# A change to a kernel

A Trainium2 kernel in raw Bass. Each change is traced through the code before it is run; then its result is given, and at the end why.

## The inputs

From the reference program:

~~~python
kernel_name = 'mk_prb_d1_jaxref_r8_d8fdde'
_drawn_inputs = setup_inputs
def setup_inputs(seed: int=0):
    np.random.seed(seed)
    _w = jnp.asarray
    def _L0_attn_setup():
        import jax, jax.numpy as jnp
        import numpy as np
        FEATS = 128
        HEAD = 16
        HEAD_DIM = FEATS // HEAD
        EPS = 1e-12
        def _l2norm(t):
            n = jnp.sqrt(jnp.sum(t * t, axis=-1, keepdims=True))
            return t / jnp.maximum(n, EPS)
        key = jax.random.key(seed)
        ks = jax.random.split(key, 10)
        s = 0.02
        inp = {'x': jax.random.normal(ks[0], (4, 256, FEATS), dtype=jnp.float32), 'Wq': jax.random.normal(ks[1], (FEATS, FEATS), dtype=jnp.float32) * s, 'bq': jnp.zeros((FEATS,), dtype=jnp.float32), 'Wk': jax.random.normal(ks[2], (FEATS, FEATS), dtype=jnp.float32) * s, 'bk': jnp.zeros((FEATS,), dtype=jnp.float32), 'Wv': jax.random.normal(ks[3], (FEATS, FEATS), dtype=jnp.float32) * s, 'bv': jnp.zeros((FEATS,), dtype=jnp.float32), 'Wo': jax.random.normal(ks[4], (FEATS, FEATS), dtype=jnp.float32) * s, 'bo': jnp.zeros((FEATS,), dtype=jnp.float32), 'm': jnp.full((HEAD,), 0.5, dtype=jnp.float32)}
        return inp
    _L0_attn_in = _L0_attn_setup()
    def _L0_ffn_setup():
        import jax, jax.numpy as jnp
        import numpy as np
        D_MODEL = 128
        HIDDEN = 512
        N_EXPERTS = 8
        TOP_K = 2
        key = jax.random.key(seed)
        k_x, k_r, k_w1, k_w2 = jax.random.split(key, 4)
        x = jax.random.normal(k_x, (2, 128, D_MODEL), dtype=jnp.float32)
        Wr = jax.random.normal(k_r, (D_MODEL, N_EXPERTS), dtype=jnp.float32) * 0.02
        W1 = jax.random.normal(k_w1, (N_EXPERTS, D_MODEL, HIDDEN), dtype=jnp.float32) * 0.02
        W2 = jax.random.normal(k_w2, (N_EXPERTS, HIDDEN, D_MODEL), dtype=jnp.float32) * 0.02
        return {'x': x, 'Wr': Wr, 'W1': W1, 'W2': W2}
    _L0_ffn_in = _L0_ffn_setup()
    _d = {'L0_attn_x': _L0_attn_in['x'], 'L0_attn_Wq': _L0_attn_in['Wq'], 'L0_attn_bq': _L0_attn_in['bq'], 'L0_attn_Wk': _L0_attn_in['Wk'], 'L0_attn_bk': _L0_attn_in['bk'], 'L0_attn_Wv': _L0_attn_in['Wv'], 'L0_attn_bv': _L0_attn_in['bv'], 'L0_attn_Wo': _L0_attn_in['Wo'], 'L0_attn_bo': _L0_attn_in['bo'], 'L0_attn_m': _L0_attn_in['m'], 'L0_ffn_Wr': _L0_ffn_in['Wr'], 'L0_ffn_W1': _L0_ffn_in['W1'], 'L0_ffn_W2': _L0_ffn_in['W2']}
    _x0 = _d['L0_attn_x']
    _d['L0_attn_x'] = jax.random.normal(jax.random.fold_in(jax.random.key(seed), 1), (32, 256, 128), dtype=_x0.dtype)
    del _x0
    return _d
def setup_inputs(seed=0):
    import zlib
    import numpy as np
    out = dict(_drawn_inputs(seed))
    spreads = {'L0_attn_bq': (0.0, 0.642),
     'L0_attn_bk': (0.0, 0.312),
     'L0_attn_bv': (0.0, 0.311),
     'L0_attn_bo': (0.0, 0.1),
     'L0_attn_m': (0.5, 0.6)}
    factors = {'L0_attn_Wk': 3.613, 'L0_attn_Wv': 3.775}
    for name, (base, spread) in spreads.items():
        noise = np.random.default_rng([zlib.crc32(name.encode()), seed]).standard_normal(out[name].shape)
        drawn = base * np.exp(spread * noise) if base else spread * noise
        out[name] = jnp.asarray(drawn.astype(out[name].dtype))
    for name, factor in factors.items():
        out[name] = (out[name] * factor).astype(out[name].dtype)
    return out
~~~

## The kernel

This version passes the check below.

~~~python
from contextlib import ExitStack
import numpy as np
import concourse.bass as bass
from concourse import mybir
F32 = mybir.dt.float32
BF16 = mybir.dt.bfloat16
I32 = mybir.dt.int32
U32 = mybir.dt.uint32
ALU = mybir.AluOpType
ACT = mybir.ActivationFunctionType
AX = mybir.AxisListType
P = 128
NB, NT, F = 32, 256, 128
S = NT // P
TILES = NB * S
TOKENS = NB * NT
H, HD = 16, 8
E, HID = 8, 512
HC = HID // P
REGION = 8448
assert REGION >= TOKENS + P and REGION % 256 == 0
TOK, GAP = 2 * F, 2 * F + 1
ROW = 2 * F + 2
PAD_TOKEN = float(1 << 20)
FT = TOKENS // P + E
XCH = 4
U, U2 = 4, 8
def steps(eng, u, head, full, hi, body):
    assert head % u == 0 and (full - head) % u == 0
    for i in range(head):
        body(i, i % u)
    with eng.Fori(0, (full - head) // u) as v:
        for k in range(u):
            body(v * u + (head + k), k)
    for i in range(full, hi):
        body(i, i % u)
def wait(eng, sem, n):
    if not (isinstance(n, int) and n <= 0):
        eng.wait_ge(sem, n)
def fixed_first(eng, sem, n, *later):
    for value in later:
        if not isinstance(value, int):
            eng.compute_val(value)
    eng.wait_ge(sem, n)
def stage(u, i, r, lag, count, fn):
    if isinstance(i, int) and not 0 <= i - lag < count:
        return
    fn(i - lag, (r - lag) % u)
def block_kernel(nc, x, Wq, bq, Wk, bk, Wv, bv, Wo, bo, m, Wr, W1, W2, out):
    ctx = ExitStack()
    with ctx:
        def sb(name, shape, dt=F32):
            return ctx.enter_context(nc.sbuf_tensor(name, shape, dt))
        def sem(name):
            return ctx.enter_context(nc.semaphore(name))
        x_sb = sb("x_sb", [P, NB, S * F])
        w1_sb = sb("w1_sb", [P, E, HID])
        w2_sb = sb("w2_sb", [P, E, HC * F])
        wqk = sb("wqk", [P, 2 * F])
        wvr = sb("wvr", [P, F + E])
        wo = sb("wo", [P, F])
        ident = sb("ident", [P, P])
        head_scale = sb("head_scale", [P, F])
        tri = sb("tri", [P, P], BF16)
        ones = sb("ones", [P, P], BF16)
        region0 = sb("region0", [1, S, E], BF16)
        NBIAS = 2 * F + F + E + F
        bias3 = sb("bias3", [3, NBIAS])
        rest3 = sb("rest3", [3, 2, NBIAS])
        part3 = sb("part3", [3, 2, NBIAS], BF16)
        below = sb("below", [3, 2])
        bias_parts = sb("bias_parts", [3, NBIAS], BF16)
        out_bias2 = sb("out_bias2", [3, S, F], BF16)
        expert_no = sb("expert_no", [P, E])
        m_row = sb("m_row", [P, H])
        m_work = sb("m_work", [P, 4, H])
        rowi = sb("rowi", [P, 2], I32)
        coli = sb("coli", [P, 2, P], I32)
        rowf = sb("rowf", [P, 1])
        same_head = sb("same_head", [P, P])
        eps = sb("eps", [P, 1])
        tile_no = sb("tile_no", [P, 1])
        first_tile = sb("first_tile", [P, E])
        ones8 = sb("ones8", [P, E])
        rstd = sb("rstd", [P, TILES])
        shift = sb("shift", [P, TILES])
        info = sb("info", [P, TILES, 2])
        stats = sb("stats", [P, U, S, 6])
        meanvar = sb("meanvar", [P, U, S, 2])
        std = sb("std", [P, U * S])
        xn = sb("xn", [P, U, S * F])
        xnT = sb("xnT", [P, U, S * P])
        q_raw = sb("q_raw", [P, U, S * F])
        squares = sb("squares", [P, U, S * 2 * F])
        sumsq = sb("sumsq", [P, U, S * 2 * H])
        clamped = sb("clamped", [P, U, S * 2 * H])
        norm = sb("norm", [P, U, S * 2 * H])
        rnorm = sb("rnorm", [P, U, S, 2 * H])
        kn = sb("kn", [P, U, S * F])
        qn = sb("qn", [P, U, S * F])
        qnT = sb("qnT", [P, U, S * P])
        vr = sb("vr", [P, U, S, F + E])
        kvT = sb("kvT", [P, U, F])
        mat = sb("mat", [P, U, F])
        top8 = sb("top8", [P, U, S, E])
        topidx = sb("topidx", [P, U, S, E], U32)
        onehot = sb("onehot", [P, U, S, E], BF16)
        seen = sb("seen", [P, S, E], BF16)
        prefix1 = sb("prefix1", [P, U, S, E])
        place = sb("place", [P, U, S], I32)
        rows = sb("rows", [P, U, S, ROW])
        pad_rows = sb("pad_rows", [P, ROW])
        ends_i = sb("ends_i", [1, E], I32)
        up_i = sb("up_i", [P, 2, E], I32)
        tiles = sb("tiles", [P, 3, E])
        reached = sb("reached", [P, 2, E])
        entry = sb("entry", [P, 5])
        table = sb("table", [1, 2, P], I32)
        grows = sb("grows", [P, U2, ROW])
        token = sb("token", [P, U2, 1], I32)
        tanh_gap = sb("tanh_gap", [P, U2, 1])
        weight = sb("weight", [P, U2, 1])
        w1_now = sb("w1_now", [P, U2, HID])
        gT = sb("gT", [P, U2, P])
        hT = sb("hT", [P, U2, HID])
        orows = sb("orows", [P, U2, F])
        banks = [ctx.enter_context(nc.psum_tensor(f"bank{i}", [P, 512], F32)) for i in range(8)]
        turn_ps, vr_ps, kvT_ps, mat_ps, place_ps, o_ps = banks[0:6]
        qk_ps = banks[6:8]
        gT_ps, h_ps, y_ps = banks[0:2], banks[2:4], banks[4:6]
        rows_dram = nc.dram_tensor("rows_dram", (E * REGION + P, ROW), F32, kind="Internal").ap()
        x_loaded = [sem(f"x_loaded{c}") for c in range(NB // XCH)]
        w_loaded, bias_loaded, ffn_loaded = sem("w_loaded"), sem("bias_loaded"), sem("ffn_loaded")
        consts_pool, pool_chain = sem("consts_pool"), sem("pool_chain")
        dve_chain = sem("dve_chain")
        exp_m, sigmoid_m = sem("exp_m"), sem("sigmoid_m")
        bias_ready, scale_ready = sem("bias_ready"), sem("scale_ready")
        stats_ready, meanvar_ready, std_ready = sem("stats_ready"), sem("meanvar_ready"), sem("std_ready")
        rstd_ready, shift_ready = sem("rstd_ready"), sem("shift_ready")
        xn_ready = sem("xn_ready")
        xT_in_psum, xT_ready = sem("xT_in_psum"), sem("xT_ready")
        qk_in_psum, vr_in_psum = sem("qk_in_psum"), sem("vr_in_psum")
        q_ready, squares_ready, vr_ready = sem("q_ready"), sem("squares_ready"), sem("vr_ready")
        sumsq_ready, clamped_ready = sem("sumsq_ready"), sem("clamped_ready")
        norm_ready, rnorm_ready = sem("norm_ready"), sem("rnorm_ready")
        kn_ready, qn_ready = sem("kn_ready"), sem("qn_ready")
        qT_in_psum, qT_ready = sem("qT_in_psum"), sem("qT_ready")
        kvT_in_psum, kvT_ready = sem("kvT_in_psum"), sem("kvT_ready")
        mat_in_psum, mat_ready = sem("mat_in_psum"), sem("mat_ready")
        o_in_psum, sum_ready = sem("o_in_psum"), sem("sum_ready")
        top_ready, topidx_ready, gap_ready = sem("top_ready"), sem("topidx_ready"), sem("gap_ready")
        onehot_ready, seen_ready = sem("onehot_ready"), sem("seen_ready")
        prefix_in_psum, prefix1_ready, place_ready = sem("prefix_in_psum"), sem("prefix1_ready"), sem("place_ready")
        info_ready, rown_ready = sem("info_ready"), sem("rown_ready")
        scattered = [sem(f"scattered{r}") for r in range(U)]
        ends_in_psum, ends_ready = sem("ends_in_psum"), sem("ends_ready")
        entries_ready, table_in_psum, table_ready = sem("entries_ready"), sem("table_in_psum"), sem("table_ready")
        pads_written = sem("pads_written")
        g_loaded = [sem(f"g_loaded{r}") for r in range(U2)]
        token_ready, tanh_ready, weight_ready = sem("token_ready"), sem("tanh_ready"), sem("weight_ready")
        w1_staged = sem("w1_staged")
        gT_in_psum, gT_ready = sem("gT_in_psum"), sem("gT_ready")
        h_in_psum, hT_ready = sem("h_in_psum"), sem("hT_ready")
        y_in_psum, orows_ready = sem("y_in_psum"), sem("orows_ready")
        stored = [sem(f"stored{r}") for r in range(U2)]
        x_dram = x.rearrange("b (p s) f -> p b (s f)", s=S)
        out_rows = out.rearrange("b t f -> (b t) f")
        def heads(ap):
            return ap.rearrange("p (g d) -> p g d", d=HD)
        def one(ap):
            return ap.rearrange("p a f -> p (a f)")
        def after_round(eng, sems, c, r, per_use):
            u = len(sems)
            if not (isinstance(c, int) and c < u):
                eng.wait_ge(sems[r], (c - r) // u * per_use)
        HEAD1, END1 = 12, NB + 10
        HEAD2, END2 = 8, FT + 3
        ctx.enter_context(nc.allow_low_precision(reason="row numbers are integers below 2^24"))
        block = ctx.enter_context(nc.Block())
        @block.sync
        def _(sp):
            def load_x(c):
                b = slice(c * XCH, (c + 1) * XCH)
                sp.dma_start(x_sb[:, b, :], x_dram[:, b, :]).then_inc(x_loaded[c], 16)
            load_x(0)
            for dst, src in ((wvr[:, 0:F], Wv), (wvr[:, F:F + E], Wr), (wqk[:, 0:F], Wq), (wqk[:, F:2 * F], Wk),
                             (wo[:], Wo)):
                sp.dma_start(dst, src).then_inc(w_loaded, 16)
            for c in range(1, NB // XCH):
                load_x(c)
            sp.dma_start(w1_sb[:], W1.rearrange("e d h -> d e h")).then_inc(ffn_loaded, 16)
            sp.dma_start(w2_sb[:].rearrange("p e (c d) -> p e c d", c=HC),
                         W2.rearrange("e (c p) d -> p e c d", p=P)).then_inc(ffn_loaded, 16)
            sp.wait_ge(consts_pool, 1)
            sp.dma_start(rows_dram[E * REGION:E * REGION + P, :], pad_rows[:]).then_inc(pads_written, 16)
            sp.wait_ge(ends_ready, 1)
            ends = [sp.value_load(ends_i[0:1, e:e + 1], min_val=0, max_val=E * REGION) for e in range(E)]
            for end in ends:
                sp.dma_start(rows_dram[bass.ds(end, P), :], pad_rows[:]).then_inc(pads_written, 16)
            sp.wait_ge(table_ready, 1)
            for r in range(U):
                sp.wait_ge(scattered[r], 16 * S * (NB // U))
            sp.wait_ge(pads_written, 16 * (E + 1))
            def load_rows(j, r):
                wait(sp, orows_ready, j - U2 + 1)
                wait(sp, token_ready, j - U2 + 1)
                wait(sp, gT_in_psum, j - U2 + 1)
                row = sp.value_load(table[0:1, 1, bass.ds(j, 1)], min_val=0, max_val=E * REGION)
                sp.dma_start(grows[:, r, :], rows_dram[bass.ds(row, P), :]).then_inc(g_loaded[r], 16)
            steps(sp, U2, HEAD2, FT, FT, load_rows)
            for r in range(U2):
                sp.wait_ge(stored[r], 16 * (FT // U2))
        @block.gpsimd
        def _(pool):
            G = nc.gpsimd
            G.memset(pad_rows[:], 0.0).then_inc(pool_chain, 1)
            G.memset(ident[:], 0.0)
            G.memset(tri[:], 1.0)
            G.memset(ones[:], 1.0)
            G.memset(seen[:], 0.0)
            G.memset(eps[:], 1e-5)
            G.memset(ones8[:], 1.0)
            G.memset(below[:], -1.0).then_inc(pool_chain, 1)
            pool.wait_ge(pool_chain, 1)
            G.memset(pad_rows[:, TOK:TOK + 1], PAD_TOKEN).then_inc(consts_pool, 1)
            def iota(dst, pattern, lane):
                return G.iota(dst, pattern, base=0, channel_multiplier=lane, allow_small_or_imprecise_dtypes=True)
            iota(region0[0:1], [[0, S], [REGION, E]], 0)
            iota(expert_no[:], [[1, E]], 0)
            iota(tile_no[:], [[0, 1]], 1)
            iota(first_tile[:], [[REGION // P, E]], 0)
            iota(info[:, :, 0], [[NT, NB], [1, S]], S)
            iota(rowi[:, 0:1], [[0, 1]], 1)
            iota(coli[:, 0, :], [[1, P]], 0).then_inc(consts_pool, 1)
            pool.wait_ge(pool_chain, 2)
            G.affine_select(out=ident[:], in_=ident[:], compare_op=ALU.not_equal, fill=1.0, base=0,
                            pattern=[[-1, P]], channel_multiplier=1)
            G.affine_select(out=tri[:], in_=tri[:], compare_op=ALU.is_gt, fill=0.0, base=0,
                            pattern=[[1, P]], channel_multiplier=-1)
            G.affine_select(out=below[:], in_=below[:], compare_op=ALU.is_gt, fill=0.0, base=0,
                            pattern=[[-1, 2]], channel_multiplier=1).then_inc(consts_pool, 1)
            pool.wait_ge(consts_pool, 3)
            def scale_q(c, r):
                pool.wait_ge(rnorm_ready, c + 1)
                pool.wait_ge(q_ready, c + 1)
                wait(pool, qT_in_psum, c - U + 1)
                G.tensor_tensor(qn[:, r, :].rearrange("p (s g d) -> p s g d", s=S, d=HD),
                                q_raw[:, r, :].rearrange("p (s g d) -> p s g d", s=S, d=HD),
                                rnorm[:, r, :, 0:H].unsqueeze(3).broadcast_to([P, S, H, HD]),
                                ALU.mult).then_inc(qn_ready, 1)
            def logit_gap(c, r):
                pool.wait_ge(top_ready, c + 1)
                G.tensor_tensor(info[:, bass.ds(c * S, S), 1], top8[:, r, :, 0], top8[:, r, :, 1],
                                ALU.subtract).then_inc(gap_ready, 1)
            def copy_info(c, r):
                pool.wait_ge(gap_ready, c + 1)
                after_round(pool, scattered, c, r, 16 * S)
                G.tensor_copy(rows[:, r, :, TOK:ROW], info[:, bass.ds(c * S, S), :]).then_inc(info_ready, 1)
            def scatter(c, r):
                fixed_first(pool, consts_pool, 3, c + 1)
                pool.wait_ge(rown_ready, c + 1)
                pool.wait_ge(sum_ready, c + 1)
                pool.wait_ge(place_ready, c + 1)
                pool.wait_ge(info_ready, c + 1)
                for s in range(S):
                    G.indirect_dma_start(
                        rows_dram, bass.IndirectOffsetOnAxis(ap=place[:, r, s:s + 1], axis=0),
                        rows[:, r, s, :], None).then_inc(scattered[r], 16)
            def step1(i, r):
                stage(U, i, r, 8, NB, scale_q)
                stage(U, i, r, 8, NB, copy_info)
                stage(U, i, r, 10, NB, scatter)
                stage(U, i, r, 7, NB, logit_gap)
            steps(pool, U, HEAD1, NB, END1, step1)
            def store(j, r):
                fixed_first(pool, table_ready, 1, j + 1)
                pool.wait_ge(orows_ready, j + 1)
                pool.wait_ge(token_ready, j + 1)
                G.indirect_dma_start(
                    out_rows, bass.IndirectOffsetOnAxis(ap=token[:, r, :], axis=0),
                    orows[:, r, :], None, bounds_check=TOKENS - 1, oob_is_err=False).then_inc(stored[r], 16)
            def step2(i, r):
                stage(U2, i, r, 3, FT, store)
            steps(pool, U2, HEAD2, FT, END2, step2)
        @block.scalar
        def _(act):
            A = nc.scalar
            act.dma_start(m_row[:], m.partition_broadcast(P)).then_inc(bias_loaded, 16)
            for n, b in enumerate((bq, bk, bv)):
                act.dma_start(bias3[:, n * F:(n + 1) * F], b.partition_broadcast(3)).then_inc(bias_loaded, 16)
            act.dma_start(bias3[:, NBIAS - F:NBIAS], bo.partition_broadcast(3)).then_inc(bias_loaded, 16)
            act.wait_ge(bias_loaded, 16 * 5)
            A.activation(m_work[:, 0, :], m_row[:], ACT.Exp, scale=-1.0).then_inc(exp_m, 1)
            act.wait_ge(sigmoid_m, 1)
            A.activation(m_work[:, 3, :], m_work[:, 2, :], ACT.Exp, scale=-float(np.log(NT))).then_inc(exp_m, 1)
            act.wait_ge(consts_pool, 3)
            def std_of(c, r):
                if r != U - 1:
                    return
                act.wait_ge(meanvar_ready, c + 1)
                wait(act, rstd_ready, (c - r) // U)
                A.activation(std[:], meanvar[:].rearrange("p u s t -> p (u s) t")[:, :, 1], ACT.Sqrt,
                             bias=eps[:, 0:1]).then_inc(std_ready, 1)
            def normalised(dst, c, s):
                t = bass.ds(c * S + s, 1)
                return A.activation(dst, one(x_sb[:, bass.ds(c, 1), s * F:(s + 1) * F]), ACT.Identity,
                                    bias=shift[:, t], scale=rstd[:, t])
            def normalise(s):
                def of_batch(c, r):
                    act.wait_ge(shift_ready, (c - r) // U + 1)
                    wait(act, xT_in_psum, c - U + 1)
                    wait(act, rown_ready, c - U + 1)
                    normalised(xn[:, r, s * F:(s + 1) * F], c, s).then_inc(xn_ready, 1)
                return of_batch
            def xT_copy(c, r):
                act.wait_ge(xT_in_psum, c + 1)
                wait(act, vr_in_psum, c - U + 1)
                A.copy(xnT[:, r, :], turn_ps[:, 0:S * P]).then_inc(xT_ready, 1)
            def take_qk(c, r):
                act.wait_ge(qk_in_psum, c + 1)
                wait(act, qn_ready, c - U + 1)
                wait(act, sumsq_ready, c - U + 1)
                A.activation(squares[:, r, :], qk_ps[r % 2][:], ACT.Square).then_inc(squares_ready, 1)
                A.copy(q_raw[:, r, :].rearrange("p (s f) -> p s f", s=S),
                       qk_ps[r % 2][:].rearrange("p (s f) -> p s f", s=S)[:, :, 0:F]).then_inc(q_ready, 1)
            def take_vr(c, r):
                act.wait_ge(vr_in_psum, c + 1)
                wait(act, kvT_in_psum, c - U + 1)
                wait(act, topidx_ready, c - U + 1)
                A.copy(vr[:, r], vr_ps[:, 0:S * (F + E)].rearrange("p (s f) -> p s f", s=S)).then_inc(vr_ready, 1)
            def norms(c, r):
                act.wait_ge(clamped_ready, c + 1)
                wait(act, rnorm_ready, c - U + 1)
                A.activation(norm[:, r, :], clamped[:, r, :], ACT.Sqrt).then_inc(norm_ready, 1)
            def qT_copy(c, r):
                act.wait_ge(qT_in_psum, c + 1)
                wait(act, o_in_psum, c - U + 2)
                A.copy(qnT[:, r, :], turn_ps[:, 0:S * P]).then_inc(qT_ready, 1)
            def mat_copy(c, r):
                act.wait_ge(mat_in_psum, c + 1)
                wait(act, o_in_psum, c - U + 2)
                A.copy(mat[:, r, :], mat_ps[:, 0:F]).then_inc(mat_ready, 1)
            def row_features(c, r):
                after_round(act, scattered, c, r, 16 * S)
                act.wait_ge(xn_ready, S * c + S)
                A.copy(rows[:, r, :, 0:F], xn[:, r, :].rearrange("p (s f) -> p s f", s=S)).then_inc(rown_ready, 1)
            def step1(i, r):
                stage(U, i, r, 9, NB, qT_copy)
                stage(U, i, r, 7, NB, take_qk)
                stage(U, i, r, 4, NB, normalise(0))
                stage(U, i, r, 6, NB, take_vr)
                stage(U, i, r, 4, NB, normalise(1))
                stage(U, i, r, 7, NB, norms)
                stage(U, i, r, 7, NB, row_features)
                stage(U, i, r, 5, NB, xT_copy)
                stage(U, i, r, 9, NB, mat_copy)
                stage(U, i, r, 0, NB, std_of)
            steps(act, U, HEAD1, NB, END1, step1)
            def tanh(j, r):
                act.wait_ge(g_loaded[r], (j - r) // U2 * 16 + 16)
                wait(act, weight_ready, j - U2 + 1)
                A.activation(tanh_gap[:, r, :], grows[:, r, GAP:GAP + 1], ACT.Tanh, scale=0.5).then_inc(tanh_ready, 1)
            def gelu(j, r):
                act.wait_ge(h_in_psum, j + 1)
                wait(act, y_in_psum, j - U2 + 1)
                A.activation(hT[:, r, :], h_ps[r % 2][:], ACT.Gelu).then_inc(hT_ready, 1)
            def step2(i, r):
                stage(U2, i, r, 0, FT, tanh)
                stage(U2, i, r, 1, FT, gelu)
            steps(act, U2, HEAD2, FT, END2, step2)
        @block.vector
        def _(dve):
            V = nc.vector
            links = [0]
            def link(ins):
                links[0] += 1
                ins.then_inc(dve_chain, 1)
                dve.wait_ge(dve_chain, links[0])
            def split_biases():
                dve.wait_ge(bias_loaded, 16 * 5)
                link(V.memset(bias3[:, 3 * F:3 * F + E], 0.0))
                rest = bias3[:]
                for n in range(2):
                    link(V.tensor_copy(part3[:, n, :], rest))
                    link(V.scalar_tensor_tensor(out=rest3[:, n, :], in0=part3[:, n, :], scalar=below[:, n:n + 1],
                                                in1=rest, op0=ALU.mult, op1=ALU.add))
                    rest = rest3[:, n, :]
                link(V.tensor_copy(bias_parts[:], rest))
                V.tensor_copy(out_bias2[:], bias_parts[:, NBIAS - F:NBIAS].unsqueeze(1).broadcast_to([3, S, F])
                              ).then_inc(bias_ready, 1)
            def sigmoid_of_m():
                dve.wait_ge(exp_m, 1)
                link(V.tensor_scalar(m_work[:, 1, :], m_work[:, 0, :], 1.0, None, ALU.add))
                V.reciprocal(m_work[:, 2, :], m_work[:, 1, :]).then_inc(sigmoid_m, 1)
            def scale_matrix():
                link(V.tensor_scalar(rowi[:, 1:2], rowi[:, 0:1], 3, None, ALU.arith_shift_right))
                link(V.tensor_scalar(coli[:, 1, :], coli[:, 0, :], 3, None, ALU.arith_shift_right))
                link(V.tensor_copy(rowf[:], rowi[:, 1:2]))
                link(V.tensor_scalar(same_head[:], coli[:, 1, :], rowf[:, 0:1], None, ALU.is_equal))
                dve.wait_ge(exp_m, 2)
                V.tensor_tensor(heads(head_scale[:]), heads(same_head[:]),
                                m_work[:, 3, :].unsqueeze(2).broadcast_to([P, H, HD]), ALU.mult).then_inc(scale_ready, 1)
            def statistics(c, r):
                if isinstance(c, int):
                    dve.wait_ge(x_loaded[c // XCH], 16)
                if isinstance(c, int) and c == HEAD1 - 1:
                    for n in range(HEAD1 // XCH, NB // XCH):
                        dve.wait_ge(x_loaded[n], 16)
                wait(dve, meanvar_ready, c - U + 1)
                for s in range(S):
                    ins = V.bn_stats(stats[:, r, s, :], one(x_sb[:, bass.ds(c, 1), s * F:(s + 1) * F]))
                ins.then_inc(stats_ready, 1)
            def aggregate(c, r):
                fixed_first(dve, x_loaded[0], 16, c + 1, (c - r) // U)
                dve.wait_ge(stats_ready, c + 1)
                wait(dve, shift_ready, (c - r) // U)
                for s in range(S):
                    ins = V.bn_aggr(meanvar[:, r, s, :], stats[:, r, s, :])
                ins.then_inc(meanvar_ready, 1)
            def rstd_of(c, r):
                if r != U - 1:
                    return
                dve.wait_ge(std_ready, (c - r) // U + 1)
                V.reciprocal(rstd[:, bass.ds((c - r) * S, U * S)], std[:]).then_inc(rstd_ready, 1)
            def shift_of(c, r):
                if r != U - 1:
                    return
                dve.wait_ge(rstd_ready, (c - r) // U + 1)
                t = bass.ds((c - r) * S, U * S)
                V.scalar_tensor_tensor(out=shift[:, t], in0=meanvar[:].rearrange("p u s t -> p (u s) t")[:, :, 0],
                                       scalar=-1.0, in1=rstd[:, t], op0=ALU.mult, op1=ALU.mult
                                       ).then_inc(shift_ready, 1)
            def sum_squares(c, r):
                dve.wait_ge(squares_ready, c + 1)
                wait(dve, clamped_ready, c - U + 1)
                V.tensor_reduce(sumsq[:, r, :], heads(squares[:, r, :]), AX.X, ALU.add).then_inc(sumsq_ready, 1)
            def top(c, r):
                fixed_first(dve, consts_pool, 3, c + 1, c - U + 1)
                dve.wait_ge(vr_ready, c + 1)
                wait(dve, gap_ready, c - U + 1)
                for s in range(S):
                    ins = V.max(top8[:, r, s, :], vr[:, r, s, F:F + E])
                ins.then_inc(top_ready, 1)
            def top_index(c, r):
                fixed_first(dve, consts_pool, 3, c + 1, c - U + 1)
                dve.wait_ge(top_ready, c + 1)
                wait(dve, onehot_ready, c - U + 1)
                for s in range(S):
                    ins = V.max_index(topidx[:, r, s, :], top8[:, r, s, :], vr[:, r, s, F:F + E])
                ins.then_inc(topidx_ready, 1)
            def one_hot(c, r):
                dve.wait_ge(topidx_ready, c + 1)
                wait(dve, seen_ready, c - U + 1)
                V.tensor_tensor(onehot[:, r], expert_no[:].unsqueeze(1).broadcast_to([P, S, E]),
                                topidx[:, r, :, 0:1].broadcast_to([P, S, E]), ALU.is_equal).then_inc(onehot_ready, 1)
            def mask_prefix(c, r):
                dve.wait_ge(prefix_in_psum, c + 1)
                wait(dve, place_ready, c - U + 1)
                V.tensor_tensor(prefix1[:, r], place_ps[:, 0:S * E].rearrange("p (s e) -> p s e", s=S),
                                onehot[:, r], ALU.mult).then_inc(prefix1_ready, 1)
                wait(dve, seen_ready, c)
                V.tensor_tensor(seen[:], seen[:], onehot[:, r], ALU.add).then_inc(seen_ready, 1)
            def find_place(c, r):
                dve.wait_ge(prefix1_ready, c + 1)
                after_round(dve, scattered, c, r, 16 * S)
                V.tensor_reduce(place[:, r, :], prefix1[:, r], AX.X, ALU.add).then_inc(place_ready, 1)
            def clamp(c, r):
                dve.wait_ge(sumsq_ready, c + 1)
                wait(dve, norm_ready, c - U + 1)
                V.tensor_scalar(clamped[:, r, :], sumsq[:, r, :], 1e-24, None, ALU.max).then_inc(clamped_ready, 1)
            def reciprocal_norms(c, r):
                dve.wait_ge(norm_ready, c + 1)
                wait(dve, qn_ready, c - U + 1)
                wait(dve, kn_ready, c - U + 1)
                V.reciprocal(rnorm[:, r].rearrange("p s h -> p (s h)"), norm[:, r, :]).then_inc(rnorm_ready, 1)
            def scale_k(c, r):
                dve.wait_ge(rnorm_ready, c + 1)
                dve.wait_ge(q_ready, c + 1)
                wait(dve, kvT_in_psum, c - U + 1)
                V.tensor_tensor(kn[:, r, :].rearrange("p (s g d) -> p s g d", s=S, d=HD),
                                qk_ps[r % 2][:].rearrange("p (s g d) -> p s g d", s=S, d=HD)[:, :, H:2 * H, :],
                                rnorm[:, r, :, H:2 * H].unsqueeze(3).broadcast_to([P, S, H, HD]),
                                ALU.mult).then_inc(kn_ready, 1)
            def mask_kvT(c, r):
                dve.wait_ge(kvT_in_psum, c + 1)
                wait(dve, mat_in_psum, c - U + 2)
                V.tensor_tensor(kvT[:, r, :], kvT_ps[:, 0:F], head_scale[:], ALU.mult).then_inc(kvT_ready, 1)
            def add_attention(c, r):
                dve.wait_ge(o_in_psum, c + 1)
                dve.wait_ge(info_ready, c + 1)
                V.tensor_tensor(rows[:, r, :, F:2 * F], o_ps[:, 0:S * F].rearrange("p (s f) -> p s f", s=S),
                                one(x_sb[:, bass.ds(c, 1), :]).rearrange("p (s f) -> p s f", s=S), ALU.add
                                ).then_inc(sum_ready, 1)
            def list_ends():
                dve.wait_ge(ends_in_psum, 1)
                V.tensor_copy(ends_i[:], place_ps[0:1, 0:E]).then_inc(ends_ready, 1)
            def tile_table():
                dve.wait_ge(ends_in_psum, 1)
                link(V.tensor_scalar(up_i[:, 0, :], place_ps[:, 0:E], float(P - 1), None, ALU.add))
                link(V.tensor_scalar(up_i[:, 1, :], up_i[:, 0, :], P.bit_length() - 1, None, ALU.arith_shift_right))
                link(V.tensor_tensor(tiles[:, 0, :], up_i[:, 1, :], first_tile[:], ALU.subtract))
                V.tensor_scalar(tiles[:, 2, :], tiles[:, 0, :], -float(P), float(REGION), ALU.mult, ALU.add)
                link(V.tensor_tensor_scan(tiles[:, 1, :], ones8[:], tiles[:, 0, :], 0.0, ALU.mult, ALU.add))
                link(V.tensor_scalar(reached[:, 0, :], tiles[:, 1, :], tile_no[:], None, ALU.is_le))
                V.tensor_reduce(entry[:, 0:1], reached[:, 0, :], AX.X, ALU.add)
                link(V.tensor_tensor(reached[:, 1, :], reached[:, 0, :], tiles[:, 2, :], ALU.mult))
                link(V.tensor_reduce(entry[:, 1:2], reached[:, 1, :], AX.X, ALU.add))
                link(V.scalar_tensor_tensor(out=entry[:, 2:3], in0=tile_no[:], scalar=float(P), in1=entry[:, 1:2],
                                            op0=ALU.mult, op1=ALU.add))
                V.tensor_scalar(entry[:, 3:4], entry[:, 0:1], float(E - 1), None, ALU.min)
                V.tensor_scalar(entry[:, 4:5], entry[:, 2:3], float(E * REGION), None, ALU.min
                                ).then_inc(entries_ready, 1)
            def table_copy():
                dve.wait_ge(table_in_psum, 1)
                V.tensor_copy(table[:], place_ps[0:1, 0:2 * P].rearrange("p (a b) -> p a b", a=2)
                              ).then_inc(table_ready, 1)
            def step1(i, r):
                if isinstance(i, int) and i == U:
                    dve.wait_ge(consts_pool, 3)
                    split_biases()
                if isinstance(i, int) and i == U + 1:
                    scale_matrix()
                stage(U, i, r, 1, NB, rstd_of)
                stage(U, i, r, 0, NB, statistics)
                stage(U, i, r, 9, NB, mask_kvT)
                stage(U, i, r, 10, NB, add_attention)
                stage(U, i, r, 1, NB, shift_of)
                stage(U, i, r, 7, NB, sum_squares)
                stage(U, i, r, 7, NB, top)
                stage(U, i, r, 7, NB, clamp)
                stage(U, i, r, 8, NB, mask_prefix)
                stage(U, i, r, 7, NB, top_index)
                stage(U, i, r, 0, NB, aggregate)
                stage(U, i, r, 7, NB, one_hot)
                if isinstance(i, int) and i == U - 1:
                    sigmoid_of_m()
                stage(U, i, r, 8, NB, find_place)
                stage(U, i, r, 7, NB, reciprocal_norms)
                stage(U, i, r, 7, NB, scale_k)
                if isinstance(i, int) and i == NB + 8:
                    list_ends()
                if isinstance(i, int) and i == NB + 8:
                    tile_table()
                if isinstance(i, int) and i == NB + 9:
                    table_copy()
            steps(dve, U, HEAD1, NB, END1, step1)
            dve.wait_ge(ffn_loaded, 32)
            def stage_w1(j, r):
                e = dve.value_load(table[0:1, 0, bass.ds(j, 1)], min_val=0, max_val=E - 1)
                wait(dve, h_in_psum, j - U2 + 1)
                V.tensor_copy(w1_now[:, r, :], one(w1_sb[:, bass.ds(e, 1), :])).then_inc(w1_staged, 1)
            def gT_copy(j, r):
                dve.wait_ge(gT_in_psum, j + 1)
                wait(dve, h_in_psum, j - U2 + 1)
                V.tensor_copy(gT[:, r, :], gT_ps[r % 2][:, 0:P]).then_inc(gT_ready, 1)
            def token_of(j, r):
                dve.wait_ge(g_loaded[r], (j - r) // U2 * 16 + 16)
                after_round(dve, stored, j, r, 16)
                V.tensor_copy(token[:, r, :], grows[:, r, TOK:TOK + 1]).then_inc(token_ready, 1)
            def weight_of(j, r):
                dve.wait_ge(tanh_ready, j + 1)
                wait(dve, orows_ready, j - U2 + 1)
                V.tensor_scalar(weight[:, r, :], tanh_gap[:, r, :], 0.5, 0.5, ALU.mult, ALU.add
                                ).then_inc(weight_ready, 1)
            def finish(j, r):
                dve.wait_ge(y_in_psum, j + 1)
                dve.wait_ge(weight_ready, j + 1)
                after_round(dve, stored, j, r, 16)
                V.scalar_tensor_tensor(out=orows[:, r, :], in0=y_ps[r % 2][:, 0:F], scalar=weight[:, r, :],
                                       in1=grows[:, r, F:2 * F], op0=ALU.mult, op1=ALU.add
                                       ).then_inc(orows_ready, 1)
            def step2(i, r):
                stage(U2, i, r, 0, FT, gT_copy)
                stage(U2, i, r, 0, FT, stage_w1)
                stage(U2, i, r, 1, FT, weight_of)
                stage(U2, i, r, 2, FT, finish)
                stage(U2, i, r, 0, FT, token_of)
            steps(dve, U2, HEAD2, FT, END2, step2)
        @block.tensor
        def _(pe):
            T = nc.tensor
            pe.wait_ge(consts_pool, 3)
            def transposes(c, r):
                pe.wait_ge(xn_ready, S * c + S)
                wait(pe, qT_ready, c - 3)
                for s in range(S):
                    ins = T.transpose(turn_ps[:, s * P:(s + 1) * P], xn[:, r, s * F:(s + 1) * F], ident[:])
                ins.then_inc(xT_in_psum, 1)
            def q_transposes(c, r):
                pe.wait_ge(qn_ready, c + 1)
                pe.wait_ge(xT_ready, c + 4 if not isinstance(c, int) else min(c + 4, NB))
                wait(pe, qT_ready, c)
                for s in range(S):
                    ins = T.transpose(turn_ps[:, s * P:(s + 1) * P], qn[:, r, s * F:(s + 1) * F], ident[:])
                ins.then_inc(qT_in_psum, 1)
            def project(c, r):
                if isinstance(c, int) and c == 0:
                    pe.wait_ge(bias_ready, 1)
                    pe.wait_ge(w_loaded, 16 * 5)
                pe.wait_ge(xT_ready, c + 1)
                wait(pe, vr_ready, c)
                for s in range(S):
                    o = vr_ps[:, s * (F + E):(s + 1) * (F + E)]
                    T.matmul(o, ones[0:3, :], bias_parts[:, 2 * F:3 * F + E], start=True, stop=False)
                    ins = T.matmul(o, xnT[:, r, s * P:(s + 1) * P], wvr[:], start=False, stop=True)
                ins.then_inc(vr_in_psum, 1)
                wait(pe, kn_ready, c - 1)
                for s in range(S):
                    o = qk_ps[r % 2][:, s * 2 * F:(s + 1) * 2 * F]
                    T.matmul(o, ones[0:3, :], bias_parts[:, 0:2 * F], start=True, stop=False)
                    ins = T.matmul(o, xnT[:, r, s * P:(s + 1) * P], wqk[:], start=False, stop=True)
                ins.then_inc(qk_in_psum, 1)
            def earlier_tokens(last):
                T.matmul(place_ps[:, 0:S * E], ones[0:1, :], region0[0:1], start=True, stop=False)
                for s in range(S):
                    ins = T.matmul(place_ps[:, 0:S * E], ones[:], seen[:, s:s + 1, :].broadcast_to([P, S, E]),
                                   start=False, stop=last and s == S - 1)
                return ins
            def prefixes(c, r):
                pe.wait_ge(onehot_ready, c + 1)
                wait(pe, seen_ready, c)
                wait(pe, prefix1_ready, c)
                earlier_tokens(False)
                T.matmul(place_ps[:, E:2 * E], ones[:], onehot[:, r, 0, :], start=False, stop=False)
                T.matmul(place_ps[:, 0:S * E], tri[:], onehot[:, r], start=False, stop=True
                         ).then_inc(prefix_in_psum, 1)
            def kv_product(c, r):
                pe.wait_ge(kn_ready, c + 1)
                pe.wait_ge(vr_ready, c + 1)
                wait(pe, kvT_ready, c)
                for s in range(S):
                    ins = T.matmul(kvT_ps[:, 0:F], vr[:, r, s, 0:F], kn[:, r, s * F:(s + 1) * F],
                                   start=(s == 0), stop=(s == S - 1))
                ins.then_inc(kvT_in_psum, 1)
            def with_wo(c, r):
                pe.wait_ge(kvT_ready, c + 1)
                wait(pe, mat_ready, c)
                T.matmul(mat_ps[:, 0:F], kvT[:, r, :], wo[:], start=True, stop=True).then_inc(mat_in_psum, 1)
            def attend(c, r):
                pe.wait_ge(qT_ready, c + 1)
                pe.wait_ge(mat_ready, c + 1)
                wait(pe, sum_ready, c)
                T.matmul(o_ps[:, 0:S * F], ones[0:3, :], out_bias2[:].rearrange("p s f -> p (s f)"),
                         start=True, stop=False)
                for s in range(S):
                    ins = T.matmul(o_ps[:, s * F:(s + 1) * F], qnT[:, r, s * P:(s + 1) * P], mat[:, r, :],
                                   start=False, stop=(s == S - 1))
                ins.then_inc(o_in_psum, 1)
            def step1(i, r):
                if isinstance(i, int) and i == NB + 8:
                    pe.wait_ge(seen_ready, NB)
                    pe.wait_ge(prefix1_ready, NB)
                    earlier_tokens(True).then_inc(ends_in_psum, 1)
                stage(U, i, r, 8, NB, prefixes)
                stage(U, i, r, 10, NB, attend)
                stage(U, i, r, 6, NB, project)
                stage(U, i, r, 5, NB, transposes)
                stage(U, i, r, 8, NB, kv_product)
                stage(U, i, r, 9, NB, with_wo)
                stage(U, i, r, 8, NB, q_transposes)
                if isinstance(i, int) and i == NB + 9:
                    pe.wait_ge(entries_ready, 1)
                    for n in range(2):
                        ins = T.matmul(place_ps[0:1, n * P:(n + 1) * P], entry[:, 3 + n:4 + n], ident[:],
                                       start=True, stop=True)
                    ins.then_inc(table_in_psum, 1)
            steps(pe, U, HEAD1, NB, END1, step1)
            pe.wait_ge(table_ready, 1)
            pe.wait_ge(ffn_loaded, 32)
            pe.wait_ge(qT_ready, NB)
            pe.wait_ge(kvT_ready, NB)
            pe.wait_ge(mat_ready, NB)
            pe.wait_ge(sum_ready, NB)
            def g_transpose(j, r):
                pe.wait_ge(g_loaded[r], (j - r) // U2 * 16 + 16)
                wait(pe, gT_ready, j - 1)
                T.transpose(gT_ps[r % 2][:, 0:P], grows[:, r, 0:F], ident[:]).then_inc(gT_in_psum, 1)
            def up(j, r):
                pe.wait_ge(gT_ready, j + 1)
                pe.wait_ge(w1_staged, j + 1)
                wait(pe, hT_ready, j - 1)
                for n in range(HC):
                    ins = T.matmul(h_ps[r % 2][:, n * P:(n + 1) * P], w1_now[:, r, n * P:(n + 1) * P],
                                   gT[:, r, :], start=True, stop=True)
                ins.then_inc(h_in_psum, 1)
            def down(j, r):
                e = pe.value_load(table[0:1, 0, bass.ds(j, 1)], min_val=0, max_val=E - 1)
                pe.wait_ge(hT_ready, j + 1)
                wait(pe, orows_ready, j - 1)
                for n in range(HC):
                    ins = T.matmul(y_ps[r % 2][:, 0:F], hT[:, r, n * P:(n + 1) * P],
                                   one(w2_sb[:, bass.ds(e, 1), n * F:(n + 1) * F]),
                                   start=(n == 0), stop=(n == HC - 1))
                ins.then_inc(y_in_psum, 1)
            def step2(i, r):
                stage(U2, i, r, 0, FT, g_transpose)
                stage(U2, i, r, 1, FT, up)
                stage(U2, i, r, 2, FT, down)
            steps(pe, U2, HEAD2, FT, END2, step2)
_INS = ["L0_attn_x", "L0_attn_Wq", "L0_attn_bq", "L0_attn_Wk", "L0_attn_bk", "L0_attn_Wv", "L0_attn_bv",
        "L0_attn_Wo", "L0_attn_bo", "L0_attn_m", "L0_ffn_Wr", "L0_ffn_W1", "L0_ffn_W2"]
_OUTS = [((NB, NT, F), "float32")]
def kernel(**inputs):
    import numpy as _np
    import concourse.bacc as _bacc
    from concourse import mybir as _mybir
    from concourse.bass_utils import run_bass_kernel_spmd as _run
    nc = _bacc.Bacc("TRN2", target_bir_lowering=False, num_devices=1)
    arrays, args = {}, []
    for name in _INS:
        a = _np.ascontiguousarray(inputs[name])
        arrays[f"in_{name}_dram"] = a
        args.append(nc.dram_tensor(f"in_{name}_dram", a.shape, _mybir.dt.from_np(a.dtype), kind="ExternalInput").ap())
    for i, (shape, dtype) in enumerate(_OUTS):
        dt = _mybir.dt.from_np(_np.dtype(dtype))
        args.append(nc.dram_tensor(f"out_{i}_dram", shape, dt, kind="ExternalOutput").ap())
    block_kernel(nc, *args)
    r = _run(nc, [arrays], core_ids=[0])
    got = tuple(r.results[0][f"out_{i}_dram"] for i in range(len(_OUTS)))
    return got[0]
~~~

## The check

Each version is built for the chip and then run in the instruction-level simulator with its race detector on. The run must end, and the outputs must be finite and agree with the reference within bounds. A version can fail by a data race, a semaphore race, a deadlock, NaN or inf, wrong values, a read of memory that it has not written, or a refusal by the build. The simulator fills memory that was never written with NaN and refuses most reads of bytes that still belong to an earlier tile. The race detector takes semaphore waits and drains, with what follows from them, as order. Queue order serves between TensorE's matmuls and transposes, except in the row-tile case below; on another engine it does not order a compute instruction's write after an earlier compute instruction's read, whatever the distance. It also counts as data races, when nothing orders them, two engines on one PSUM bank and 32-partition quadrant, reads included; two matmuls from different row tiles of one tiling mode into one bank and quadrant; and two Pool instructions in which different Q7 cores both read or both write the same 16 partitions, the cores being counted from each operand's start partition. A wait on an engine's compute instruction covers its earlier compute instructions. Most reads of SBUF or PSUM bytes last written under another tensor's name are refused, padding included.

## Change 1, to the kernel above

~~~diff
--- before.py
+++ after.py
@@ -349,12 +349,12 @@
                 stage(U, i, r, 7, NB, take_qk)
                 stage(U, i, r, 4, NB, normalise(0))
                 stage(U, i, r, 6, NB, take_vr)
+                stage(U, i, r, 7, NB, norms)
+                stage(U, i, r, 0, NB, std_of)
                 stage(U, i, r, 4, NB, normalise(1))
-                stage(U, i, r, 7, NB, norms)
-                stage(U, i, r, 7, NB, row_features)
                 stage(U, i, r, 5, NB, xT_copy)
                 stage(U, i, r, 9, NB, mat_copy)
-                stage(U, i, r, 0, NB, std_of)
+                stage(U, i, r, 7, NB, row_features)
             steps(act, U, HEAD1, NB, END1, step1)
             def tanh(j, r):
                 act.wait_ge(g_loaded[r], (j - r) // U2 * 16 + 16)
@@ -515,27 +515,27 @@
                 V.tensor_copy(table[:], place_ps[0:1, 0:2 * P].rearrange("p (a b) -> p a b", a=2)
                               ).then_inc(table_ready, 1)
             def step1(i, r):
+                if isinstance(i, int) and i == U - 1:
+                    sigmoid_of_m()
                 if isinstance(i, int) and i == U:
                     dve.wait_ge(consts_pool, 3)
                     split_biases()
                 if isinstance(i, int) and i == U + 1:
                     scale_matrix()
-                stage(U, i, r, 1, NB, rstd_of)
                 stage(U, i, r, 0, NB, statistics)
                 stage(U, i, r, 9, NB, mask_kvT)
                 stage(U, i, r, 10, NB, add_attention)
-                stage(U, i, r, 1, NB, shift_of)
                 stage(U, i, r, 7, NB, sum_squares)
+                stage(U, i, r, 0, NB, aggregate)
                 stage(U, i, r, 7, NB, top)
                 stage(U, i, r, 7, NB, clamp)
                 stage(U, i, r, 8, NB, mask_prefix)
                 stage(U, i, r, 7, NB, top_index)
-                stage(U, i, r, 0, NB, aggregate)
+                stage(U, i, r, 8, NB, find_place)
+                stage(U, i, r, 0, NB, rstd_of)
                 stage(U, i, r, 7, NB, one_hot)
-                if isinstance(i, int) and i == U - 1:
-                    sigmoid_of_m()
-                stage(U, i, r, 8, NB, find_place)
                 stage(U, i, r, 7, NB, reciprocal_norms)
+                stage(U, i, r, 0, NB, shift_of)
                 stage(U, i, r, 7, NB, scale_k)
                 if isinstance(i, int) and i == NB + 8:
                     list_ends()
~~~

### Trace

1. The diff, in order.
 - ACT `step1`: `norms` and `std_of` move ahead of `normalise(1)`. `row_features` moves to the end. Buffers: `norm`, `std`, `xn`, `rows[..0:F]`.
 - DVE `step1`: `sigmoid_of_m` moves to the start of step 3 (`m_work`, `dve_chain`).
 - `rstd_of` and `shift_of` go from lag 1 to lag 0 and sit later in the step (`std`, `rstd`, `shift`).
 - `aggregate` moves ahead of `top`. `find_place` moves ahead of `one_hot`.
 - No shape, bank or semaphore is new.

2. Does `sigmoid_of_m` deadlock at step 3? It waits `exp_m` 1, which ACT's prologue gives after its own bias DMAs. ACT then waits `sigmoid_m` 1, needing only this block. `links` still counts sigmoid before `split_biases` (step 4), so the `dve_chain` values stay in program order. It reads only `m_work`, so the `consts_pool` wait at step 4 is not missed.

3. First group: step 3, r = 3. DVE runs `aggregate(3)`, making `meanvar_ready` 4, then `rstd_of(3)` waits `std_ready` (3-3)//4+1 = 1. ACT `std_of(3)` waits `meanvar_ready` 4, already issued ahead of the waiting reciprocal. `shift_of(3)` waits `rstd_ready` 1, issued before it. `normalise(0)` of batch 0 at step 4 needs `shift_ready` 1, now available one step sooner.

4. Does DVE now block at step i (r = 3) on an ACT `std_of(i)` that sits behind work needing later DVE instructions? ACT's predecessors in step i are `qT_copy(i-9)`, `take_qk(i-7)`, `normalise(0)(i-4)`, `take_vr(i-6)` and `norms(i-7)`. At i = 7:
 - `take_qk(0)` needs project(0) from PE step 6, which needs `bias_ready` (DVE step 4) and `xT_ready` 1 (ACT step 5).
 - `take_vr(1)` needs project(1)'s `vr_in_psum`, incremented before project's `kn_ready` wait. It needs `xT_ready` 2 from ACT step 6.
 - `norms(0)` needs `clamped_ready` 1. `clamp` stands before the moved `rstd_of`, as does `sum_squares`, so this is not circular.

5. Step 11, the fuller case. `qT_copy(2)` needs q_transposes(2) in PE step 10, which waits `xT_ready` 6: `xT_copy(5)`, ACT step 10. `take_vr(5)` needs project(5) in PE step 11, behind prefixes(3) (`onehot_ready` 4, DVE step 10) and attend(1) (`mat_ready` 2, ACT step 10; `sum_ready` 1, DVE step 10). None needs DVE after its step-11 `rstd_of`.

6. The other direction: DVE before `rstd_of` must not need ACT after `std_of`. At step 11, `mask_kvT(2)` uses PE step 10. `add_attention(1)` uses attend(1) and `info_ready` 2. `top(4)` uses `vr_ready` 5 from ACT step 10. `mask_prefix(3)` uses prefixes(3). `find_place(3)` is below the first `after_round` threshold; at step 15, c = 7 waits scattered batch 3, issued by Pool at its step 13 from `rown_ready` 4 (ACT step 10). No cycle. In the `Fori` body k = 3 gives the same lags; the last group is i = 31, inside the loop, and the stages stop after it.

7. Overwrites around the statistics. `aggregate(4)` writes `meanvar` after `shift_ready` 1, which follows `rstd` and hence `std_of`'s read. `std_of(7)` waits `rstd_ready` 1 before rewriting `std`. `rstd` and `shift` take fresh 8-column slices per group. The Trainium skill says a same-engine read-after-write needs a semaphore; `shift_of` has `rstd_ready`.

8. Does late `row_features` expose `xn` or `rows`? `normalise` of batch c waits `rown_ready` c-3, batch c-4, run at ACT step c+3, before step c+4. `row_features` keeps its `scattered` wait and `xn_ready`; `scatter` waits `rown_ready`. Closed.

9. Does `xT_copy` lose implied cover? Its `vr_in_psum` wait does not reach the qk matmuls of batch c-4, but `take_qk(c-2)`, still earlier in that ACT step, waits `qk_in_psum` c-1. That covers them.

10. `one_hot(c)` rewrites `onehot` behind `seen_ready` c-3, after `mask_prefix(c-4)` and its PE reads. `find_place` waits `prefix1_ready` and `after_round`, independent of `one_hot`. `take_vr` still waits `topidx_ready`. PSUM accesses keep their waits: `scale_k` has `q_ready`, `mask_prefix` has `prefix_in_psum`.

11. Weighing: the riskiest change is the same-step round trip `aggregate` → `std_of` → `rstd_of`. It closes because `clamp` and `aggregate` precede `rstd_of`, and `std_of` depends on nothing later. The forecast is a pass.

Verdict before the run: it passes the check (chance of passing: 93 in 100).

### Result

The version passed the check.

## Why change 1 passed

A near version deadlocked:

~~~text
DeadlockException: Deadlock detected!
simulate(): machine quiescent with 15 timeline(s) still parked — deadlock:
  Core 0: ACT waits for DVE, DVE waits for ACT.
  The program has branches, so an instruction said to be still to come may never run.
  Core 0: ACT is stuck at I-1077 (Activation, kernel.py:295): sigmoid_m (Sem115) is 0 and must be >= 1. DVE I-1886 (Reciprocal, kernel.py:394) would add 1, but comes 2 instructions after I-1882, where DVE is stuck.
  Core 0: DVE is stuck at I-1882 (Reciprocal, kernel.py:424): std_ready (Sem120) is 0 and must be >= 1. ACT I-1080 (A
~~~

From that version to this one:

~~~diff
--- before.py
+++ after.py
@@ -516,4 +516,6 @@
                               ).then_inc(table_ready, 1)
             def step1(i, r):
+                if isinstance(i, int) and i == U - 1:
+                    sigmoid_of_m()
                 if isinstance(i, int) and i == U:
                     dve.wait_ge(consts_pool, 3)
@@ -533,6 +535,4 @@
                 stage(U, i, r, 0, NB, rstd_of)
                 stage(U, i, r, 7, NB, one_hot)
-                if isinstance(i, int) and i == U - 1:
-                    sigmoid_of_m()
                 stage(U, i, r, 7, NB, reciprocal_norms)
                 stage(U, i, r, 0, NB, shift_of)
~~~

The place most easily broken is the order of `sigmoid_of_m()` and `rstd_of` in DVE step 3. With lag 0, `rstd_of(3)` waits `std_ready` 1, given by `std_of(3)` on ACT. ACT reaches `std_of(3)` only after its prologue line `act.wait_ge(sigmoid_m, 1)`. The sole increment of `sigmoid_m` is the reciprocal in `sigmoid_of_m`.

In the near version that block stood after `rstd_of`. The message shows it: ACT is stuck with `sigmoid_m` at 0, DVE is stuck at a Reciprocal with `std_ready` at 0, and the Reciprocal that would add to `sigmoid_m` comes 2 instructions later. The giver of `std_ready` is cut off in the message; by the code it is `std_of`'s Sqrt, the only instruction that adds to `std_ready`.

Here `if isinstance(i, int) and i == U - 1:` opens the step, so the block is issued first. Its only wait on another engine is for `exp_m` 1, which ACT issues before its `sigmoid_m` wait.

For later groups, `take_qk` and `norms` on ACT precede `std_of`, while `sum_squares` and `clamp` on DVE precede `rstd_of`, so no cycle forms. The rule comes from code and message: a wait must not stand, on its own queue, ahead of the instruction its giver needs.

On a chip. No chip run of this version is shown, and a pass in the simulator leaves that open.

The trace in hindsight. Step 2 decided it: the moved block needs only `exp_m` 1 and releases ACT's prologue. Steps 3 to 6 close the round trip in the first and later groups, and their recounted values hold. The trace did not say that `std_of(3)` lies behind `sigmoid_m`, so that `sigmoid_of_m` must precede `rstd_of`; step 11 credits only `clamp` and `aggregate`. The pass settles the doubts about the lag-0 round trip, the late `row_features` and the earlier `find_place` in the simulator.

To carry over. When a change shortens a stage's lag so that one engine waits within the same step for another, check the other engine's prologue too: every increment it still waits for from the waiting engine must be issued, on that engine's queue, ahead of the new wait.
